# A change to a kernel

A Trainium2 kernel in raw Bass. Each change is traced through the code before it is run; then its result is given, and at the end why.

## The inputs

From the reference program:

~~~python
kernel_name = 'mk_sandwich_d2_jaxref_r8_4a3301'
~~~

The reference program's inputs, by name, type and shape:

~~~text
L0_attn_x: float32 [2, 1024, 128]
L0_attn_Wq: float32 [512, 128]
L0_attn_Wk: float32 [512, 128]
L0_attn_Wv: float32 [1024, 128]
L0_ffn_gate_w: float32 [8, 128]
L0_ffn_w1: float32 [8, 128, 128]
L0_ffn_b1: float32 [8, 128]
L0_ffn_w2: float32 [8, 128, 128]
L0_ffn_b2: float32 [8, 128]
L0_ffn_w3: float32 [8, 128, 128]
L0_ffn_b3: float32 [8, 128]
L0_ffn_sw1: float32 [256, 128]
L0_ffn_sw2: float32 [256, 128]
L0_ffn_sw3: float32 [128, 256]
L1_attn_Wq: float32 [128, 128]
L1_attn_bq: float32 [128]
L1_attn_Wk: float32 [128, 128]
L1_attn_bk: float32 [128]
L1_attn_Wv: float32 [128, 128]
L1_attn_bv: float32 [128]
L1_attn_Wo: float32 [128, 128]
L1_attn_bo: float32 [128]
L1_ffn_wqkv: float32 [2, 128, 1536]
L1_ffn_q_scale: float32 [2, 64]
L1_ffn_k_scale: float32 [2, 64]
L1_ffn_wo: float32 [2, 512, 128]
L1_ffn_ln_g: float32 [2, 128]
L1_ffn_ln_b: float32 [2, 128]
L1_ffn_w1: float32 [2, 128, 682]
L1_ffn_b1: float32 [2, 682]
L1_ffn_w2: float32 [2, 341, 128]
L1_ffn_b2: float32 [2, 128]
~~~

## The kernel

This version passes the check below. Parts that the changes do not touch are left out, as marked.

~~~python
from contextlib import ExitStack
import concourse.bass as bass
from concourse import mybir
F32 = mybir.dt.float32
BF16 = mybir.dt.bfloat16
U32 = mybir.dt.uint32
ALU = mybir.AluOpType
ACT = mybir.ActivationFunctionType
AX_X = mybir.AxisListType.X
P = 128
D = 128
BATCH, SEQ = 2, 1024
TOK = BATCH * SEQ
TILES = TOK // P
QT = SEQ // P
CH = 512
NCH = TOK // CH
# ... lines 18 to 20 left out
PAIRS = H0 // 2
E0, HE, I0 = 8, 128, 256
H1, HD1 = 16, 8
GROUPS = H1 // 4
STRIP = 32
DEPTH, H2, HD2, WIN = 2, 8, 64, 64
INNER = H2 * HD2
QK = 8.0
HID = int(D * 4 * 2 / 3)
ARENA = 15360
NPB = 4
class Chain:
    def __init__(self, eng, sem, base=0):
        self.eng, self.sem, self.base, self.n = eng, sem, base, 0
# ... lines 35 to 39 left out
    def step(self, ins):
        self.link(ins)
        self.settle()
def build(nc, a, out, UNTIL=4):
    with ExitStack() as ctx:
        def sb(name, shape, dt=F32):
            return ctx.enter_context(nc.sbuf_tensor(name, shape, dt))
        def sem(name):
            return ctx.enter_context(nc.semaphore(name))
        x_sb = sb("x_sb", [P, TILES, D])
        xn = sb("xn", [P, TILES, D])
        xT = sb("xT", [P, TOK])
        yT = sb("yT", [P, TOK])
        ident = sb("ident", [P, P])
# ... lines 54 to 58 left out
        ps = ctx.enter_context(nc.psum_tensor("ps", [P, 8, CH], F32))
        q_st = sb("q_st", [P, SEQ])
        k_st = sb("k_st", [P, SEQ])
        v_st = sb("v_st", [P, QT, 256])
        probs = sb("probs", [P, NPB, SEQ])
        probsT = sb("probsT", [P, 2, QT, CH])
        negmax = sb("negmax", [P, 2 * STRIP])
        rowsum = sb("rowsum", [P, 2 * STRIP])
        rrow = sb("rrow", [P, 2 * STRIP])
# ... lines 68 to 75 stand in the diff
        def carve(at, *shape):
            n = 1
            for x in shape:
                n *= x
            v = arena[:, at:at + n]
            if len(shape) > 1:
                names = "abcd"[:len(shape)]
                v = v.rearrange(f"p ({' '.join(names)}) -> p {' '.join(names)}",
                                **{c: x for c, x in zip(names[1:], shape[1:])})
            return v, at + n
        fnat, at = carve(0, 30, P)
        gnat = sb("gnat", [STRIP, P])
        fT, at = carve(at, E0 + 1, 3, P)
        swT, at = carve(at, 6, P)
# ... lines 90 to 92 left out
        sel_f, at = carve(at, E0, 2, P)
        sel_f = sel_f[0:STRIP]
        sel, at = carve(at, (E0 + 1) * P)
# ... lines 96 to 101 left out
        e_sel = work2[0:STRIP, 2304:2560].bitcast(BF16).rearrange("p (s n c) -> p s n c", s=2, n=2)
        ws = probsT[:, :, :, :].rearrange("p a k c -> p (a k) c")
        e_xs, e_mask, e_h, e_t3, e_t = (ws[:, 2 * i:2 * i + 2, :] for i in range(5))
        e_sg, e_sh = ws[:, 10:12, :], ws[:, 12:14, :]
        gw = probs[:, 0, :].rearrange("p (n t e) -> p n t e", t=TILES, e=E0)
# ... lines 107 to 127 stand in the diff
        M1 = [(0, P), (P, P), (2 * P, HID - 2 * P)]
        SUB = P // WIN
        w4qkv = work2[:, :].rearrange("p (l n) -> p l n", l=DEPTH)
        w4o = w0v[:, 0:4, :].rearrange("p s c -> p (s c)").rearrange("p (l n c) -> p l n c", l=DEPTH, c=P)
        b4 = sb("b4", [P, DEPTH, 9])
# ... lines 133 to 135 left out
        rot_c, at = carve(0, TILES, 2, HD2)
        rot_s, at = carve(at, TILES, 2, HD2)
        base_c, at = carve(at, QT, 2, HD2)
        base_s, at = carve(at, QT, 2, HD2)
        mask_f, at = carve(at, 2, P)
        hT, at = carve(at, WIN + TOK)
        l_qkv, at = carve(at, 3 * INNER)
        l_o, at = carve(at, 4, P)
        l_up, at = carve(at, 2 * HID)
        l_down, at = carve(at, 3, P)
        w4up, at = carve(at, DEPTH, 2 * HID)
        w4down, at = carve(at, DEPTH, 3, P)
        qk_scale, at = carve(at, DEPTH, 2, HD2)
        hq, at = carve(at, 2, P)
        hv, at = carve(at, 2, P + WIN)
# ... lines 151 to 174 left out
        s_ld_c = sem("s_ld_c")
        s_ld_z = sem("s_ld_z")
# ... lines 177 to 182 left out
        s_xT = sem("s_xT")
# ... lines 184 to 230 left out
        s_e_x3 = sem("s_e_x3")
        s_e_h = sem("s_e_h")
        s_e_t3 = sem("s_e_t3")
# ... lines 234 to 248 stand in the diff
        s_c_negmax = sem("s_c_negmax")
        s_c_exp = sem("s_c_exp")
        s_c_transA = sem("s_c_transA")
        s_c_transB = sem("s_c_transB")
        s_c_evA = sem("s_c_evA")
        s_c_evB = sem("s_c_evB")
        s_c_pv = sem("s_c_pv")
        s_c_o = sem("s_c_o")
        s_c_rr = sem("s_c_rr")
        s_c_rrp = sem("s_c_rrp")
        s_c_rT = sem("s_c_rT")
        s_c_bc = sem("s_c_bc")
        s_c_oT = sem("s_c_oT")
        s_c_bp = sem("s_c_bp")
        s_c_by = sem("s_c_by")
# ... lines 264 to 306 left out
        s_f_a = sem("s_f_a")
        s_f_ge = sem("s_f_ge")
        s_f_u = sem("s_f_u")
# ... lines 310 to 315 stand in the diff
            for b in range(BATCH):
                sp.dma_start(x_sb[:, b * QT:(b + 1) * QT, :],
                             a["L0_attn_x"][b].rearrange("(t p) d -> p t d", p=P)).then_inc(s_ld_x, 16)
            sp.dma_start(ident[:, :], a["c_ident"]).then_inc(s_ld_w0, 16)
            sp.dma_start(wnat[:, 0:4, :], a["L0_attn_Wq"].rearrange("(n p) d -> p n d", p=P)).then_inc(s_ld_w0, 16)
            sp.dma_start(wnat[:, 4:8, :], a["L0_attn_Wk"].rearrange("(n p) d -> p n d", p=P)).then_inc(s_ld_w0, 16)
            sp.dma_start(wnat[:, 8:16, :], a["L0_attn_Wv"].rearrange("(n p) d -> p n d", p=P)).then_inc(s_ld_w0, 16)
            for i, w in enumerate(("L0_ffn_w1", "L0_ffn_w2", "L0_ffn_w3")):
                sp.dma_start(fnat[:, 8 * i:8 * i + 8, :], a[w].rearrange("e h d -> h e d")).then_inc(s_ld_f, 16)
            sp.dma_start(fnat[:, 24:26, :], a["L0_ffn_sw1"].rearrange("(n p) d -> p n d", p=P)).then_inc(s_ld_f, 16)
            sp.dma_start(fnat[:, 26:28, :], a["L0_ffn_sw2"].rearrange("(n p) d -> p n d", p=P)).then_inc(s_ld_f, 16)
            sp.dma_start(fnat[:, 28:30, :], a["L0_ffn_sw3"].rearrange("d (n i) -> d n i", n=2)).then_inc(s_ld_f, 16)
            for i, w in enumerate(("L0_ffn_gate_w", "L0_ffn_b1", "L0_ffn_b2", "L0_ffn_b3")):
# ... lines 329 to 336 stand in the diff
            sp.dma_start(b3o[:, :], a["L1_attn_bo"].rearrange("(d o) -> d o", o=1)).then_inc(s_ld_c, 16)
            sp.wait_ge(s_ld_z, 1)
            for j in range(4):
# ... lines 340 to 352 stand in the diff
            sp.dma_start(mask_f, a["c_mask"]).then_inc(s_ld_r, 16)
            sp.dma_start(w4up[:, :, :], a["L1_ffn_w1"].rearrange("l d n -> d l n")).then_inc(s_ld_d, 16)
            for l in range(DEPTH):
                for m, (r, n) in enumerate(M1):
                    sp.dma_start(w4down[0:n, l, m, :], a["L1_ffn_w2"][l, r:r + n, :]).then_inc(s_ld_d, 16)
                    for part in range(2):
                        sp.dma_start(b4[0:n, l, 3 * part + m:3 * part + m + 1],
                                     a["L1_ffn_b1"][l, HID * part + r:HID * part + r + n]
                                     .rearrange("(d o) -> d o", o=1)).then_inc(s_ld_d, 16)
                for m, w in enumerate(("L1_ffn_b2", "L1_ffn_ln_g", "L1_ffn_ln_b")):
                    sp.dma_start(b4[:, l, 6 + m:7 + m], a[w][l].rearrange("(d o) -> d o", o=1)).then_inc(s_ld_d, 16)
                for m, w in enumerate(("L1_ffn_q_scale", "L1_ffn_k_scale")):
                    sp.dma_start(qk_scale[:, l, m, :], a[w][l].partition_broadcast(P)).then_inc(s_ld_d, 16)
            sp.wait_ge(s_res, UNTIL)
            for b in range(BATCH):
                sp.dma_start(out[b].rearrange("(t p) d -> p t d", p=P),
                             x_sb[:, b * QT:(b + 1) * QT, :]).then_inc(s_out, 16)
            sp.wait_ge(s_out, 16 * BATCH)
# ... lines 371 to 382 left out
        def _(pe):
# ... lines 384 to 423 left out
            def a_proj_v(b, m):
                pe.wait_ge(s_a_q, m)
                for half, done in ((0, s_a_projv0), (1, s_a_projv1)):
                    if half:
                        pe.wait_ge(s_a_k, m)
                    for i in range(4):
                        kt = 4 * half + i
# ... lines 431 to 439 left out
            with pe.Fori(0, PAIRS) as p:
                for b in range(BATCH):
                    n0 = 2 * NU * p + NU * b
                    m = 2 * p + b
                    def scores(u):
                        r, qt = R0 * (u // QT), u % QT
                        if u == 0:
                            pe.wait_ge(s_a_q, m + 1)
                            pe.wait_ge(s_a_k, m + 1)
                            pe.wait_ge(s_a_v0, m + 1)
                        elif u == 1:
                            pe.wait_ge(s_a_v1, m + 1)
                        else:
                            pe.wait_ge(s_a_exp, n0 + u - 1)
                        for n in range(2):
                            ins = pe.matmul(ps[:, 2 * (u % 2) + n, :], q_st[r:r + R0, qt * P:(qt + 1) * P],
                                            k_st[r:r + R0, n * CH:(n + 1) * CH], start=True, stop=True)
                        ins.then_inc(s_a_scores, 1)
# ... lines 458 to 572 left out
                    if k >= 1:
                        down(k - 1)
                down(2 * NCH - 1)
# ... lines 576 to 629 stand in the diff
                        pe.wait_ge(s_c_evA, n0 + u + 1)
                        for kt in range(min(4, qt + 1)):
                            ins = pe.transpose(ps[:, 4, kt * P:(kt + 1) * P],
# ... lines 633 to 692 stand in the diff
            with pe.Fori(0, DEPTH) as l:
                T0 = TILES * l
                def proj_qk(t, par):
# ... lines 696 to 704 left out
                def step(t, par):
# ... lines 706 to 817 left out
        def _(dve):
            ch = Chain(dve, s_dve)
# ... lines 820 to 835 left out
            def norm_out(k):
# ... lines 837 to 841 left out
                for t in range(TILES):
                    ch.link(dve.tensor_scalar(xn[:, t, :], ps[:, t // 4, (t % 4) * P:(t % 4 + 1) * P],
                                              mv[:, t, 0:1], rstd[:, t:t + 1], ALU.subtract, ALU.mult))
# ... lines 845 to 854 stand in the diff
            dve.sem_inc(s_a_oadd, 1)
            dve.wait_ge(s_ld_x, 16 * BATCH)
            norm_in(0)
            for g, dst in enumerate((w0q[:, 0:4, :], w0k[:, 0:4, :], w0v[:, 0:2, :], w0v[:, 2:4, :])):
                dve.wait_ge(s_w0p, g + 1)
                ch.link(dve.tensor_copy(dst, ps[:, 4 + g, :].rearrange("p (n c) -> p n c", n=dst.shape[1])))
            ch.settle()
# ... lines 862 to 884 left out
            dve.memset(yT[:, :], 0.0).then_inc(s_a_ozero, 1)
            def a_evac_k(m):
                dve.wait_ge(s_a_projk, m)
                dve.tensor_copy(k_st[:, :].rearrange("p (n c) -> p n c", n=2), ps[:, 2:4, :]).then_inc(s_a_k, 1)
# ... lines 889 to 895 left out
            with dve.Fori(0, PAIRS) as p:
                for b in range(BATCH):
# ... lines 898 to 904 left out
                    def rrecip(u):
                        dve.wait_ge(s_a_exp, n0 + u + 1)
                        dve.reciprocal(rrow[:, u:u + 1], rowsum[:, u:u + 1]).then_inc(s_a_rrow, 1)
# ... lines 908 to 966 left out
            dve.sem_inc(s_G, 1)
# ... lines 968 to 977 left out
            with dve.Fori(0, E0 // 2) as i:
# ... lines 979 to 987 left out
                for k in range(2 * NCH):
# ... lines 989 to 999 left out
                    dve.scalar_tensor_tensor(out=e_t[:, k % 2, :], in0=ps[:, 7, :], scalar=e_b[:, s, 1:2],
                                             in1=e_t3[:, k % 2, :], op0=ALU.add, op1=ALU.mult)\
# ... lines 1002 to 1004 left out
                    if k == NCH + 1:
                        e_weights(0, 2 * i + 2, s_e_wA)
            norm_out(1)
# ... lines 1008 to 1031 stand in the diff
                        dve.wait_ge(s_c_scores, n0 + u + 1)
                        if u >= 2:
                            dve.wait_ge(s_c_exp, n0 + u - 1)
                        dve.sem_inc(s_c_go, 1)
                        s2 = ps[:, 2 * (u % 2):2 * (u % 2) + 2, :].rearrange("p n c -> p (n c)")[:, 0:w]
                        dve.tensor_tensor_reduce(c_sb[:, u % 2, 0:w], s2, c_T[:, j, SEQ - w:SEQ], 1.0, -3.0e38,
                                                 ALU.add, ALU.max, cmax[:, u:u + 1]).then_inc(s_c_bias, 1)
                        dve.wait_ge(s_c_bias, n0 + u + 1)
                        dve.tensor_scalar(negmax[:, u:u + 1], cmax[:, u:u + 1], -1.0, None, ALU.mult)\
                           .then_inc(s_c_negmax, 1)
                    def copy_out(u):
                        j, qt = u % 4, u // 4
                        if qt >= 4:
                            dve.wait_ge(s_c_transB, h0 + u - CU // 2 + 1)
                            dve.tensor_copy(c_pT[:, qt % 2, j, 4:qt + 1, :],
                                            ps[:, 5, 0:(qt - 3) * P].rearrange("p (k c) -> p k c", c=P))\
                               .then_inc(s_c_evB, 1)
                    for u in range(CU):
# ... lines 1050 to 1063 stand in the diff
            ch.link(dve.tensor_copy(ident_b[:, :], ident[:, :]))
            ch.link(dve.memset(hT[:, :], 0.0))
            ch.link(dve.memset(d_kT[:, :, :, :], 0.0))
            dve.wait_ge(s_ld_r, 16 * 3)
            ch.link(dve.tensor_copy(mask_b, mask_f[:, 1:2, :].to_broadcast([P, TILES, P])))
            ch.settle()
# ... lines 1070 to 1073 left out
            dve.wait_ge(s_xT, NCH * 4)
            dve.sem_inc(s_d_init, 1)
            PER_LAYER = 42
            with dve.Fori(0, DEPTH) as l:
# ... lines 1078 to 1102 left out
                dve.sem_inc(s_d_wst, 1)
# ... lines 1104 to 1130 left out
                def step(t, par):
                    n = T0 + t
                    if exists(t, 2):
                        rotate(t + 2, par)
                    if exists(t, -1):
                        dve.wait_ge(s_d_pt, n)
                        dve.tensor_copy(d_pT[:, :, :].rearrange("p h c -> p (h c)"),
                                        ps[:, 4:6, :].rearrange("p n c -> p (n c)")).then_inc(s_d_pT, 1)
                    if exists(t, 0):
                        dve.wait_ge(s_d_s, n + 1)
                        dve.tensor_reduce(d_nm[:, par, :], ps[:, 6:8, :].rearrange("p n (h c) -> p (n h) c", c=P),
                                          AX_X, ALU.max).then_inc(s_d_nm, 1)
                        dve.wait_ge(s_d_nm, n + 1)
                        dve.tensor_scalar(d_nm8[:, par, :], d_nm[:, par, :], -QK, None, ALU.mult)\
                           .then_inc(s_d_nm8, 1)
                    if exists(t, -2):
                        dve.wait_ge(s_d_w, n - 1)
                        z = xT[:, bass.ds((t - 2) * P, P)]
                        dve.tensor_tensor(z, ps[:, 3, 0:P], z, ALU.add).then_inc(s_d_z, 1)
                    if exists(t, 3):
                        copy_hq(t + 3, 1 - par)
                    if exists(t, 1):
                        copy_hv(t + 1, 1 - par)
                    if exists(t, 0):
                        dve.wait_ge(s_d_e, n + 1)
                        dve.reciprocal(d_rr[:, par, :], d_sum[:, par, :]).then_inc(s_d_rr, 1)
# ... lines 1157 to 1202 left out
        def _(act):
# ... lines 1204 to 1223 left out
            with act.Fori(0, PAIRS) as p:
                for b in range(BATCH):
                    n0 = 2 * NU * p + NU * b
                    m = 2 * p + b
                    def soft(u):
                        act.wait_ge(s_a_negmax, n0 + u + 1)
                        if u >= NPB:
                            act.wait_ge(s_a_trans, 2 * (n0 + u - NPB) + 2)
                        s2 = ps[:, 2 * (u % 2):2 * (u % 2) + 2, :].rearrange("p n c -> p (n c)")
                        act.activation(probs[:, u % NPB, :], s2, ACT.Exp, bias=negmax[:, u:u + 1],
                                       accum_out=rowsum[:, u:u + 1]).then_inc(s_a_exp, 1)
# ... lines 1235 to 1250 left out
            act.activation(gw[:, 1], gw[:, 0], ACT.Exp).then_inc(s_gexp, 1)
            for k in range(2 * NCH):
# ... lines 1253 to 1258 left out
                if k >= 3 and k % 2 == 1:
                    c = k // 2 - 1
                    act.wait_ge(s_sh_z, c + 1)
                    act.copy(yT[:, c * CH:(c + 1) * CH], ps[:, 4 + c % 2, :]).then_inc(s_sh_y, 1)
            act.wait_ge(s_sh_z, NCH)
            act.copy(yT[:, (NCH - 1) * CH:NCH * CH], ps[:, 4 + (NCH - 1) % 2, :]).then_inc(s_sh_y, 1)
            for g in range(NCH):
                act.wait_ge(s_gTp, g + 1)
                act.copy(gT[:, g * CH:(g + 1) * CH], ps[0:STRIP, 6 + g % 2, :]).then_inc(s_gT, 1)
            with act.Fori(0, E0 // 2) as i:
                n0 = 2 * NCH * i
                def mask(k):
# ... lines 1271 to 1273 left out
                    act.copy(e_mask[:, k % 2, :], ps[:, 2, :]).then_inc(s_e_mask, 1)
                mask(0)
                for k in range(2 * NCH):
# ... lines 1277 to 1279 left out
                    act.activation(e_h[:, k % 2, :], ps[:, 3 + k % 2, :], ACT.Silu,
                                   bias=e_b[:, k // NCH, 0:1]).then_inc(s_e_h, 1)
            norm_out(1)
# ... lines 1283 to 1299 stand in the diff
                    m = 2 * g + b
                    h0 = CU // 2 * m
                    def soft(u):
                        qt = u // 4
                        w = (qt + 1) * P
                        act.wait_ge(s_c_negmax, n0 + u + 1)
                        if u >= NPB:
                            v = u - NPB
                            if v // 4 >= 4:
# ... lines 1309 to 1316 stand in the diff
                        act.wait_ge(s_c_transA, n0 + u + 1)
# ... lines 1318 to 1340 stand in the diff
                               bias=bias_y[:, 0:1]).then_inc(s_c_yc, 1)
            act.wait_ge(s_c_yc, NCH)
            act.sem_inc(s_y[2], 1)
            norm_out(2)
            norm_in(3)
            with act.Fori(0, DEPTH) as l:
# ... lines 1347 to 1351 left out
                def step(t, par):
                    n = T0 + t
                    if exists(t, 0):
                        act.wait_ge(s_d_qkt, n + 1)
                        act.copy(d_qT, ps[:, 4, :].rearrange("p (m c) -> p m c", m=4)).then_inc(s_d_qT, 1)
                        act.copy(d_kT[:, par, :, :], ps[:, 5, :].rearrange("p (m c) -> p m c", m=4))\
                           .then_inc(s_d_kT, 1)
                    if exists(t, 2):
                        square(t + 2, par)
                    if exists(t, 0):
                        act.wait_ge(s_d_vp, n + 1)
                        act.copy(d_va[:, par, :], ps[:, 2, :])
                        act.copy(d_vs[:, par, :], ps[:, 3, :]).then_inc(s_d_v, 1)
                        act.wait_ge(s_d_nm8, n + 1)
                        for h in range(H2):
                            ins = act.activation(d_p[:, par, h, :], ps[:, 6 + h // 4, (h % 4) * P:(h % 4 + 1) * P],
                                                 ACT.Exp, bias=d_nm8[:, par, h:h + 1], scale=QK,
                                                 accum_out=d_sum[:, par, h:h + 1])
                        ins.then_inc(s_d_e, 1)
                    if exists(t, -1):
                        act.wait_ge(s_d_o, n)
                        act.copy(d_o[:, 1 - par, :, :], ps[:, 2, :].rearrange("p (m c) -> p m c", m=4))\
                           .then_inc(s_d_oT, 1)
# ... lines 1375 to 1378 left out
                act.activation(sd[:, :], mv[:, :, 1], ACT.Sqrt, bias=eps_c[:, 0:1]).then_inc(s_f_sd, 1)
                for g in range(NCH):
                    act.wait_ge(s_f_xp, NCH * l + g + 1)
                    act.activation(yT[:, g * CH:(g + 1) * CH], ps[:, 4 + g, :], ACT.Identity,
                                   bias=l_b[:, 8:9], scale=l_b[:, 7:8]).then_inc(s_f_yT, 1)
                for c in range(NCH):
                    for m, (r, n) in enumerate(M1):
# ... lines 1386 to 1389 left out
                        act.activation(gbuf[0:n, c % 2, m, :], ps[0:n, m, :], ACT.Gelu,
                                       bias=l_b[0:n, 3 + m:4 + m]).then_inc(s_f_ge, 1)
            norm_out(3)
        @block.gpsimd
        def _(pool):
# ... lines 1395 to 1405 left out
            pool.sem_inc(s_e_y, 2)
            pool.wait_ge(s_sh_y, NCH)
            with pool.Fori(0, E0 // 2) as i:
                for k in range(2 * NCH):
                    c = k % NCH
                    y = yT[:, c * CH:(c + 1) * CH]
                    pool.wait_ge(s_e_t, 2 * NCH * i + k + 1)
                    pool.wait_ge(s_e_y, 2 * NCH * i + k + 2)
# ... lines 1414 to 1433 stand in the diff
                def unit_norm(t, par):
                    n = T0 + t
                    kq = d_kq[par]
                    pool.wait_ge(s_d_m, n + 1)
                    pool.tensor_tensor(kq, d_mA[:, par, :], d_mB[:, par, :], ALU.add).then_inc(s_d_add, 1)
# ... lines 1439 to 1445 left out
                def step(t, par):
                    if exists(t, 2):
                        unit_norm(t + 2, par)
                    if exists(t, 0):
                        v = d_p[:, par, :, :]
                        pool.wait_ge(s_d_rr, T0 + t + 1)
                        pool.tensor_tensor(v, v, d_rr[:, par, :].unsqueeze(2).to_broadcast([P, H2, P]), ALU.mult)\
                            .then_inc(s_d_p, 1)
# ... lines 1454 to 1456 left out
def _constants():
    import numpy as np
    f = np.float32
    c = {"c_ident": np.eye(128, dtype=f)}
    e, part, r = np.meshgrid(np.arange(E0), np.arange(2), np.arange(STRIP), indexing="ij")
    pick = np.where(part == 0, (r < 24) & (r % 8 == e), r == 24 + e).astype(f)
    c["c_sel"] = np.ascontiguousarray(np.broadcast_to(pick.transpose(2, 0, 1)[..., None], (STRIP, E0, 2, P)))
    c["c_iota8"] = np.ascontiguousarray(np.broadcast_to(np.arange(E0, dtype=f), (P, TILES, E0)))
# ... lines 1465 to 1471 stand in the diff
    pos = np.arange(SEQ, dtype=f)
    angle = pos[:, None] * (f(1.0) / np.power(f(10000.0), half / f(HD2)))[None, :]
    base = (half + f(0.4 * HD2)) / f(1.4 * HD2)
    scale = np.power(base[None, :], ((pos - SEQ // 2) / f(WIN // 2))[:, None])
    cos, sin = np.cos(angle), np.sin(angle)
    both = lambda u, v: np.concatenate([u, v], axis=1)
# ... lines 1478 to 1484 left out
_INS = [
# ... lines 1486 to 1496 left out
    "L0_ffn_b1",
    "L0_ffn_b2",
    "L0_ffn_b3",
# ... lines 1500 to 1510 stand in the diff
    "L1_ffn_w2",
    "L1_ffn_b1",
    "L1_ffn_b2",
# ... lines 1514 to 1532 left out
~~~

## The check

Each version is built for the chip and then run in the instruction-level simulator with its race detector on. The run must end, and the outputs must be finite and agree with the reference within bounds. A version can fail by a data race, a semaphore race, a deadlock, NaN or inf, wrong values, a read of memory that it has not written, or a refusal by the build. The simulator fills memory that was never written with NaN and refuses most reads of bytes that still belong to an earlier tile.

## Change 1, to the kernel above

~~~diff
--- before.py
+++ after.py
@@ -68,8 +68,8 @@
         wq_st = sb("wq_st", [P, P])
         wk_st = sb("wk_st", [P, P])
         wv_st = sb("wv_st", [P, 256])
-        w0q = sb("w0q", [P, PAIRS + 1, P])
-        w0k = sb("w0k", [P, PAIRS + 1, P])
+        w0qk = sb("w0qk", [P, 2, PAIRS + 1, P])
+        w0q, w0k = w0qk[:, 0, :, :], w0qk[:, 1, :, :]
         w0v = sb("w0v", [P, PAIRS + 1, 256])
         wnat = probsT[:, 0, :, :].rearrange("p k (n c) -> p (k n) c", c=P)[:, 0:16, :]
         arena = sb("arena", [P, ARENA])
@@ -107,21 +107,27 @@
         gmax = sb("gmax", [P, TILES])
         gsum = sb("gsum", [P, TILES])
         top_i = sb("top_i", [P, TILES, E0], U32)
-        nat3 = sb("nat3", [P, 3, P])
-        w3 = sb("w3", [P, GROUPS + 1, 3, P])
+        nat3 = sb("nat3", [P, 4, P])
+        b3n = sb("b3n", [P, 3])
         w3o = sb("w3o", [P, GROUPS, P])
-        b3 = sb("b3", [P, GROUPS + 1, 3])
         b3o = sb("b3o", [P, 1])
-        c_w = sb("c_w", [P, 3, P])
-        c_b = sb("c_b", [P, 3])
         bias_y = sb("bias_y", [P, 1])
-        slopes = sb("slopes", [P, H1])
+        slopes = sb("slopes", [P, H1 + 4])
         rel = sb("rel", [P, SEQ])
         sel_q = sb("sel_q", [STRIP, QT, P])
+        v_nat = sb("v_nat", [P, TILES, P])
+        scr = nc.dram_tensor("c_parts", (2, 3, BATCH, P, SEQ), BF16, kind="Internal").ap()
+        c_qs = [q_st[:, :].bitcast(BF16).rearrange("p (c n) -> p c n", c=2),
+                yT[:, 0:SEQ].bitcast(BF16).rearrange("p (c n) -> p c n", c=2)]
+        c_ks = [k_st[:, :].bitcast(BF16).rearrange("p (c n) -> p c n", c=2),
+                yT[:, SEQ:TOK].bitcast(BF16).rearrange("p (c n) -> p c n", c=2)]
+        c_v = v_st[:, :, :].rearrange("p a b -> p (a b)").rearrange("p (b k c) -> p b k c", b=2, k=QT)
         c_sb, at = carve(0, 2, SEQ)
         c_T, at = carve(at, 4, SEQ)
-        oT, at = carve(at, GROUPS, TOK)
-        c_o, at = carve(at, 1, SEQ)
+        c_part = arena[:, ARENA - 6 * SEQ:ARENA].bitcast(BF16).rearrange("p (w b n c) -> p w b n c", w=2, b=2, n=3)
+        oT1, at = carve(at, GROUPS + 1, SEQ)
+        oT0, at = carve(at, GROUPS, SEQ)
+        c_o = w0qk[:, :, :, :].rearrange("p a b c -> p (a b c)")[:, 0:SEQ]
         c_rT = sb("c_rT", [STRIP, P])
         cmax = sb("cmax", [P, STRIP])
         c_pT = probsT[:, :, :, :].rearrange("p a k c -> p a (k c)").rearrange("p a (j k q) -> p a j k q", j=4, k=QT)
@@ -234,15 +240,19 @@
         s_e_x2 = sem("s_e_x2")
         s_e_t = sem("s_e_t")
         s_e_y = sem("s_e_y")
-        s_c_wst = sem("s_c_wst")
-        s_c_pad = sem("s_c_pad")
         s_c_go = sem("s_c_go")
-        s_c_projq = sem("s_c_projq")
-        s_c_projk = sem("s_c_projk")
+        s_c_proj = sem("s_c_proj")
+        s_c_qe = sem("s_c_qe")
+        s_c_ke = sem("s_c_ke")
+        s_c_kr = sem("s_c_kr")
+        s_c_pq = sem("s_c_pq")
+        s_c_pk = sem("s_c_pk")
+        s_c_scr = sem("s_c_scr")
+        s_c_st = [sem(f"s_c_st{b}") for b in range(BATCH)]
         s_c_projv = sem("s_c_projv")
-        s_c_q = sem("s_c_q")
-        s_c_k = sem("s_c_k")
         s_c_v = sem("s_c_v")
+        s_c_vz = sem("s_c_vz")
+        s_c_vst = sem("s_c_vst")
         s_c_T = sem("s_c_T")
         s_c_scores = sem("s_c_scores")
         s_c_bias = sem("s_c_bias")
@@ -310,6 +320,8 @@
         s_f_y = sem("s_f_y")
         s_f_z = sem("s_f_z")
         s_d_init = sem("s_d_init")
+        STACK = 16 * 24
+        CU = 4 * QT
         block = ctx.enter_context(nc.Block())
         @block.sync
         def _(sp):
@@ -329,8 +341,10 @@
                 sp.dma_start(gnat[8 * i:8 * i + 8, :], a[w]).then_inc(s_ld_f, 16)
             sp.dma_start(sel_f[:, :, :, :], a["c_sel"]).then_inc(s_ld_f, 16)
             sp.dma_start(iota8[:, :, :], a["c_iota8"]).then_inc(s_ld_f, 16)
-            for i, w in enumerate(("L1_attn_Wq", "L1_attn_Wk", "L1_attn_Wv")):
+            for i, w in enumerate(("L1_attn_Wq", "L1_attn_Wk", "L1_attn_Wv", "L1_attn_Wo")):
                 sp.dma_start(nat3[:, i, :], a[w]).then_inc(s_ld_c, 16)
+            for i, w in enumerate(("L1_attn_bq", "L1_attn_bk", "L1_attn_bv")):
+                sp.dma_start(b3n[:, i:i + 1], a[w].rearrange("(d o) -> d o", o=1)).then_inc(s_ld_c, 16)
             sp.dma_start(slopes[:, :], a["c_slopes"]).then_inc(s_ld_c, 16)
             sp.dma_start(rel[:, :], a["c_rel"]).then_inc(s_ld_c, 16)
             sp.dma_start(sel_q[:, :, :], a["c_selq"]).then_inc(s_ld_c, 16)
@@ -340,13 +354,32 @@
                 r = STRIP * j
                 sp.dma_start(w3o[r:r + HD1, :, :],
                              a["L1_attn_Wo"].rearrange("(g j e) o -> j e g o", j=4, e=HD1)[j]).then_inc(s_ld_c, 16)
-                for i, w in enumerate(("L1_attn_bq", "L1_attn_bk", "L1_attn_bv")):
-                    sp.dma_start(b3[r:r + HD1, 0:GROUPS, i],
-                                 a[w].rearrange("(g j e) -> j e g", j=4, e=HD1)[j],
-                                 allow_slow_non_contiguous=True).then_inc(s_ld_c, 16)
             sp.wait_ge(s_y[1], 1)
             sp.dma_start(w4qkv[:, :, :], a["L1_ffn_wqkv"].rearrange("l d n -> d l n")).then_inc(s_ld_d, 16)
             sp.dma_start(w4o, a["L1_ffn_wo"].rearrange("l (n p) d -> p l n d", p=P)).then_inc(s_ld_d, 16)
+            def c_stack(g, b):
+                for j in range(4):
+                    head = bass.ds((4 * g + j) * HD1, HD1)
+                    for part, times in enumerate((3, 3, 2)):
+                        r = 64 * (j % 2) + 24 * part
+                        sp.dma_start(c_qs[b][r:r + HD1 * times, j // 2, :],
+                                     scr[0, part, b, head, :].unsqueeze(0).to_broadcast([times, HD1, SEQ]))\
+                          .then_inc(s_c_st[b], 16)
+                        sp.dma_start(c_ks[b][r:r + HD1 * times, j // 2, :], scr[1, 0:times, b, head, :])\
+                          .then_inc(s_c_st[b], 16)
+            for b in range(BATCH):
+                for w, whole in ((0, s_c_pq), (1, s_c_pk)):
+                    sp.wait_ge(whole, b + 1)
+                    sp.dma_start(scr[w, :, b, :, :].rearrange("n p c -> p n c"), c_part[:, w, b, :, :])\
+                      .then_inc(s_c_scr, 16)
+                sp.wait_ge(s_c_scr, 32 * (b + 1))
+                c_stack(0, b)
+            with sp.Fori(0, GROUPS - 1) as g:
+                for b in range(BATCH):
+                    sp.wait_ge(s_c_scores, 8 * QT * g + 4 * QT * (b + 1))
+                    sp.sem_inc(s_c_go, 1)
+                    c_stack(g + 1, b)
+            sp.sem_inc(s_c_st[0], STACK)
             sp.wait_ge(s_y[2], 1)
             sp.dma_start(base_c, a["c_rotc"].rearrange("(t p) n d -> p t n d", p=P)).then_inc(s_ld_r, 16)
             sp.dma_start(base_s, a["c_rots"].rearrange("(t p) n d -> p t n d", p=P)).then_inc(s_ld_r, 16)
@@ -576,54 +609,57 @@
             pe.wait_ge(s_y[1], 1)
             norm_out(1)
             norm_in(2)
-            def c_proj_q(b):
-                for n in range(2):
-                    ins = pe.matmul(ps[:, n, :], c_w[:, 0, :], xT[:, b * SEQ + n * CH:b * SEQ + (n + 1) * CH],
+            pe.wait_ge(s_xT, NCH * 3)
+            pe.wait_ge(s_ld_c, 16 * 15)
+            pe.matmul(ps[:, 4, 0:1], nat3[:, 3, :], b3n[:, 2:3], start=True, stop=True).then_inc(s_c_bp, 1)
+            for b in range(BATCH):
+                if b == 1:
+                    pe.wait_ge(s_c_by, 1)
+                for w in range(2):
+                    for n in range(2):
+                        ins = pe.matmul(ps[:, 4 * b + 2 * w + n, :], nat3[:, w, :],
+                                        xT[:, b * SEQ + n * CH:b * SEQ + (n + 1) * CH], start=True, stop=True)
+                    ins.then_inc(s_c_proj, 1)
+            pe.wait_ge(s_c_qe, 1)
+            pe.wait_ge(s_c_ke, 1)
+            for t in range(TILES):
+                ins = pe.matmul(ps[:, t // 4, (t % 4) * P:(t % 4 + 1) * P], xT[:, t * P:(t + 1) * P],
+                                nat3[:, 2, :], start=True, stop=True)
+            ins.then_inc(s_c_projv, 1)
+            pe.wait_ge(s_c_qe, 2)
+            pe.wait_ge(s_c_ke, 4)
+            pe.wait_ge(s_c_v, 1)
+            def c_scores(b, u):
+                r, c, qt = 64 * (u % 2), u % 4 // 2, u // 4
+                w = (qt + 1) * P
+                for n in range((w + CH - 1) // CH):
+                    e = min(w, (n + 1) * CH)
+                    ins = pe.matmul(ps[:, 2 * (u % 2) + n, 0:e - n * CH],
+                                    c_qs[b][r:r + 64, c, qt * P:(qt + 1) * P],
+                                    c_ks[b][r:r + 64, c, n * CH:e], start=True, stop=True)
+                ins.then_inc(s_c_scores, 1)
+            def c_turn_sums(f, b, h0):
+                pe.wait_ge(s_c_rr, f + 1)
+                pe.wait_ge(s_c_evB, h0 + 1)
+                pe.transpose(ps[0:STRIP, 5, 0:P], rrow[:, CU * (1 - b):CU * (2 - b)], ident[:, :])\
+                  .then_inc(s_c_rrp, 1)
+            def c_spread(f, half):
+                if half == 0:
+                    pe.wait_ge(s_c_rT, f + 1)
+                else:
+                    pe.wait_ge(s_c_oT, 2 * f + 1)
+                for i in range(4):
+                    ins = pe.matmul(ps[:, 5, i * P:(i + 1) * P], sel_q[:, 4 * half + i, :], c_rT[:, :],
                                     start=True, stop=True)
-                ins.then_inc(s_c_projq, 1)
-            def c_proj_k(b):
-                for n in range(2):
-                    ins = pe.matmul(ps[:, 2 + n, :], c_w[:, 1, :], xT[:, b * SEQ + n * CH:b * SEQ + (n + 1) * CH],
-                                    start=True, stop=True)
-                ins.then_inc(s_c_projk, 1)
-            def c_proj_v(b, m):
-                pe.wait_ge(s_c_q, m)
-                for kt in range(QT):
-                    t = b * QT + kt
-                    ins = pe.matmul(ps[:, kt // 4, (kt % 4) * P:(kt % 4 + 1) * P], xT[:, t * P:(t + 1) * P],
-                                    c_w[:, 2, :], start=True, stop=True)
-                ins.then_inc(s_c_projv, 1)
-            pe.wait_ge(s_xT, NCH * 3)
-            pe.wait_ge(s_c_wst, 1)
-            pe.wait_ge(s_ld_c, 16 * 23)
-            for g in range(GROUPS):
-                ins = pe.matmul(ps[:, 4, 0:1], w3o[:, g, :], b3[:, g, 2:3], start=(g == 0), stop=(g == GROUPS - 1))
-            ins.then_inc(s_c_bp, 1)
-            c_proj_q(0)
-            c_proj_k(0)
-            c_proj_v(0, 1)
-            pe.wait_ge(s_c_by, 1)
-            CU = 4 * QT
+                ins.then_inc(s_c_bc, 1)
+            pe.wait_ge(s_c_st[0], STACK)
+            c_scores(0, 0)
+            c_scores(0, 1)
             with pe.Fori(0, GROUPS) as g:
                 for b in range(BATCH):
                     n0 = 2 * CU * g + CU * b
                     m = 2 * g + b
                     h0 = CU // 2 * m
-                    def scores(u):
-                        r, qt = STRIP * (u % 4), u // 4
-                        if u == 0:
-                            pe.wait_ge(s_c_q, m + 1)
-                            pe.wait_ge(s_c_v, m + 1)
-                            pe.wait_ge(s_c_k, m + 1)
-                        if u >= 2:
-                            pe.wait_ge(s_c_bias, n0 + u - 1)
-                        w = (qt + 1) * P
-                        for n in range((w + CH - 1) // CH):
-                            e = min(w, (n + 1) * CH)
-                            ins = pe.matmul(ps[:, 2 * (u % 2) + n, 0:e - n * CH],
-                                            q_st[r:r + STRIP, qt * P:(qt + 1) * P],
-                                            k_st[r:r + STRIP, n * CH:e], start=True, stop=True)
-                        ins.then_inc(s_c_scores, 1)
                     def turn(u):
                         qt = u // 4
                         pe.wait_ge(s_c_exp, n0 + u + 1)
@@ -633,60 +669,63 @@
                                                probs[:, u % NPB, kt * P:(kt + 1) * P], ident[:, :])
                         ins.then_inc(s_c_transA, 1)
                         if qt >= 4:
+                            if u == CU // 2:
+                                pe.wait_ge(s_c_oT, 2 * m + 2)
                             pe.wait_ge(s_c_evB, h0 + u - CU // 2 + 1)
                             for kt in range(4, qt + 1):
                                 ins = pe.transpose(ps[:, 5, (kt - 4) * P:(kt - 3) * P],
                                                    probs[:, u % NPB, kt * P:(kt + 1) * P], ident[:, :])
                             ins.then_inc(s_c_transB, 1)
                     def weigh(qt):
+                        if qt == 0:
+                            pe.wait_ge(s_c_vst, m + 1)
                         pe.wait_ge(s_c_evA, n0 + 4 * qt + 5)
                         if qt >= 4:
                             pe.wait_ge(s_c_evB, h0 + 4 * (qt - 4) + 5)
                         pe.wait_ge(s_c_o, QT * m + qt + 1)
-                        if qt < 2:
-                            pe.wait_ge(s_c_oT, m + 1)
                         for kt in range(qt + 1):
                             for j in range(4):
                                 ins = pe.matmul(ps[STRIP * j:STRIP * j + STRIP, 6 + qt % 2, 0:P],
-                                                v_st[:, kt, STRIP * j:STRIP * j + STRIP],
+                                                c_v[:, b, kt, STRIP * j:STRIP * j + STRIP],
                                                 c_pT[:, qt % 2, j, kt, :], start=(kt == 0), stop=(kt == qt),
                                                 tile_position=(0, STRIP * j))
                         ins.then_inc(s_c_pv, 1)
                     for u in range(CU):
-                        scores(u)
+                        if u >= 2:
+                            pe.wait_ge(s_c_bias, n0 + u - 1)
+                            c_scores(b, u)
                         if u >= 3:
                             turn(u - 3)
+                        if u == 2:
+                            c_turn_sums(m, b, h0)
+                        if u == 4:
+                            c_spread(m, 0)
+                        if u == 6:
+                            c_spread(m, 1)
                         if u >= 7 and u % 4 == 3:
                             weigh((u - 7) // 4)
-                    if b == 1:
-                        pe.wait_ge(s_c_wst, g + 2)
+                    pe.wait_ge(s_c_st[1 - b], STACK * (g + 1 + b))
                     pe.wait_ge(s_c_bias, n0 + CU - 1)
-                    c_proj_q(1 - b)
+                    c_scores(1 - b, 0)
                     turn(CU - 3)
                     turn(CU - 2)
                     pe.wait_ge(s_c_bias, n0 + CU)
-                    c_proj_k(1 - b)
+                    c_scores(1 - b, 1)
                     turn(CU - 1)
                     weigh(QT - 1)
-                    pe.wait_ge(s_c_rr, m + 1)
-                    pe.wait_ge(s_c_evA, n0 + CU + 1)
-                    pe.transpose(ps[0:STRIP, 4, 0:P], rrow[:, 0:CU], ident[:, :]).then_inc(s_c_rrp, 1)
-                    c_proj_v(1 - b, m + 2)
-                    pe.wait_ge(s_c_rT, m + 1)
-                    pe.wait_ge(s_c_o, QT * (m + 1) + 2)
-                    for qt in range(QT):
-                        ins = pe.matmul(ps[:, 6 + qt // 4, (qt % 4) * P:(qt % 4 + 1) * P], sel_q[:, qt, :],
-                                        c_rT[:, :], start=True, stop=True)
-                    ins.then_inc(s_c_bc, 1)
-            pe.wait_ge(s_c_oT, 2 * GROUPS + 1)
+            m = 2 * GROUPS
+            c_turn_sums(m, 0, CU // 2 * m)
+            c_spread(m, 0)
+            c_spread(m, 1)
+            pe.wait_ge(s_c_oT, 4 * GROUPS + 2)
+            pe.wait_ge(s_c_o, QT * m + 2)
             for c in range(NCH):
                 for g in range(GROUPS):
-                    ins = pe.matmul(ps[:, 4 + c, :], w3o[:, g, :], oT[:, g, c * CH:(c + 1) * CH],
+                    o = (oT0[:, g, :], oT1[:, g + 1, :])[c // 2]
+                    ins = pe.matmul(ps[:, 4 + c, :], w3o[:, g, :], o[:, (c % 2) * CH:(c % 2 + 1) * CH],
                                     start=(g == 0), stop=(g == GROUPS - 1))
                 ins.then_inc(s_c_y, 1)
             pe.wait_ge(s_c_yc, NCH)
-            pe.wait_ge(s_c_v, 2 * GROUPS + 1)
-            pe.wait_ge(s_c_k, 2 * GROUPS + 1)
             norm_out(2)
             norm_in(3)
             pe.wait_ge(s_d_init, 1)
@@ -845,10 +884,8 @@
                 ch.settle()
                 dve.tensor_tensor(x_sb[:, :, :], x_sb[:, :, :], xn[:, :, :], ALU.add).then_inc(s_res, 1)
                 dve.wait_ge(s_res, k + 1)
-            dve.memset(w3[:, :, :, :], 0.0)
             dve.memset(w3o[:, :, :], 0.0)
-            dve.memset(b4[:, :, :], 0.0)
-            dve.memset(b3[:, :, :], 0.0).then_inc(s_ld_z, 1)
+            dve.memset(b4[:, :, :], 0.0).then_inc(s_ld_z, 1)
             dve.sem_inc(s_c_evB, 1)
             dve.memset(eps_c[:, :], EPS).then_inc(s_eps, 1)
             dve.sem_inc(s_a_evB, 1)
@@ -1008,24 +1045,40 @@
             norm_in(2)
             dve.wait_ge(s_c_bp, 1)
             dve.tensor_tensor(bias_y[:, :], ps[:, 4, 0:1], b3o[:, :], ALU.add).then_inc(s_c_by, 1)
-            def c_evac_q(m):
-                dve.wait_ge(s_c_projq, m)
-                dve.tensor_scalar(q_st[:, :].rearrange("p (n c) -> p n c", n=2), ps[:, 0:2, :], c_b[:, 0:1],
-                                  HD1 ** -0.5, ALU.add, ALU.mult).then_inc(s_c_q, 1)
-            c_evac_q(1)
-            CU = 4 * QT
-            dve.sem_inc(s_c_T, 1)
+            def c_tables(g):
+                for j in range(4):
+                    ins = dve.tensor_scalar(c_T[:, j, :], rel[:, :], slopes[:, bass.ds(4 * g + j, 1)], None, ALU.mult)
+                ins.then_inc(s_c_T, 1)
+            def c_recip(b):
+                dve.reciprocal(rrow[:, CU * (1 - b):CU * (2 - b)], rowsum[:, CU * (1 - b):CU * (2 - b)])\
+                   .then_inc(s_c_rr, 1)
+            def c_divide(f, b, g, half):
+                n = slice(half * CH, (half + 1) * CH)
+                o = oT0[:, g, n] if b else oT1[:, g, n]
+                dve.wait_ge(s_c_o, QT * f + 2)
+                dve.wait_ge(s_c_bc, 2 * f + half + 1)
+                dve.tensor_tensor(o, ps[:, 5, :], c_o[:, n], ALU.mult).then_inc(s_c_oT, 1)
+            for b in range(BATCH):
+                q = probs[:, 2 * b, :]
+                dve.wait_ge(s_c_proj, 2 * b + 1)
+                dve.tensor_scalar(q.rearrange("p (n c) -> p n c", n=2), ps[:, 4 * b:4 * b + 2, :], b3n[:, 0:1],
+                                  HD1 ** -0.5, ALU.add, ALU.mult).then_inc(s_c_qe, 1)
+                dve.wait_ge(s_c_qe, b + 1)
+                ch.step(dve.tensor_copy(c_part[:, 0, b, 0, :], q))
+                ch.step(dve.tensor_tensor(q, q, c_part[:, 0, b, 0, :], ALU.subtract))
+                ch.step(dve.tensor_copy(c_part[:, 0, b, 1, :], q))
+                dve.tensor_tensor(c_part[:, 0, b, 2, :], q, c_part[:, 0, b, 1, :], ALU.subtract).then_inc(s_c_pq, 1)
+                if b == 0:
+                    c_tables(0)
+            dve.memset(c_o, 0.0)
+            ch.step(dve.memset(rowsum[:, :], 1.0))
             with dve.Fori(0, GROUPS) as g:
                 for b in range(BATCH):
                     n0 = 2 * CU * g + CU * b
                     m = 2 * g + b
                     h0 = CU // 2 * m
                     if b == 0:
-                        for j in range(4):
-                            ins = dve.tensor_scalar(c_T[:, j, :], rel[:, :], slopes[:, bass.ds(4 * g + j, 1)], None,
-                                                    ALU.mult)
-                        ins.then_inc(s_c_T, 1)
-                        dve.wait_ge(s_c_T, g + 2)
+                        dve.wait_ge(s_c_T, g + 1)
                     def bias(u):
                         j, qt = u % 4, u // 4
                         w = (qt + 1) * P
@@ -1050,14 +1103,21 @@
                         bias(u)
                         if u >= 3:
                             copy_out(u - 3)
-                    c_evac_q(m + 2)
+                        if u == 1:
+                            dve.wait_ge(s_c_exp, n0 + 1)
+                            c_recip(b)
+                        if u == 5:
+                            c_divide(m, b, g, 0)
+                        if u == 7:
+                            c_divide(m, b, g, 1)
                     for u in range(CU - 3, CU):
                         copy_out(u)
-                    dve.wait_ge(s_c_exp, n0 + CU)
-                    dve.reciprocal(rrow[:, 0:CU], rowsum[:, 0:CU]).then_inc(s_c_rr, 1)
-                    dve.wait_ge(s_c_bc, m + 1)
-                    dve.tensor_tensor(oT[:, g, b * SEQ:(b + 1) * SEQ], ps[:, 6:8, :].rearrange("p n c -> p (n c)"),
-                                      c_o[:, 0, :], ALU.mult).then_inc(s_c_oT, 1)
+                    if b == 1:
+                        c_tables(g + 1)
+            dve.wait_ge(s_c_exp, 2 * GROUPS * CU)
+            c_recip(0)
+            c_divide(2 * GROUPS, 0, GROUPS, 0)
+            c_divide(2 * GROUPS, 0, GROUPS, 1)
             norm_out(2)
             norm_in(3)
             ch.link(dve.memset(half_c[:, :], -0.5))
@@ -1283,17 +1343,26 @@
             norm_in(2)
             act.sem_inc(s_c_evA, 1)
             act.sem_inc(s_c_o, 2)
-            def c_evac_k(m):
-                act.wait_ge(s_c_projk, m)
-                act.activation(k_st[:, :].rearrange("p (n c) -> p n c", n=2), ps[:, 2:4, :], ACT.Identity,
-                               bias=c_b[:, 1:2]).then_inc(s_c_k, 1)
-            def c_evac_v(m):
-                act.wait_ge(s_c_projv, m)
-                act.copy(v_st[:, :, 0:P].rearrange("p (n k) c -> p n k c", n=2),
-                         ps[:, 0:2, :].rearrange("p n (k c) -> p n k c", k=4)).then_inc(s_c_v, 1)
-            c_evac_k(1)
-            c_evac_v(1)
-            CU = 4 * QT
+            def c_key(b, part):
+                k = probs[:, 2 * b + 1, :]
+                if part == 0:
+                    act.wait_ge(s_c_proj, 2 * b + 2)
+                    act.activation(k.rearrange("p (n c) -> p n c", n=2), ps[:, 4 * b + 2:4 * b + 4, :], ACT.Identity,
+                                   bias=b3n[:, 1:2]).then_inc(s_c_ke, 1)
+                    act.wait_ge(s_c_ke, 3 * b + 1)
+                else:
+                    act.wait_ge(s_c_kr, 2 * b + 1)
+                act.copy(c_part[:, 1, b, part, :], k).then_inc(s_c_ke, 1)
+            def c_keep_sums(f):
+                act.wait_ge(s_c_rrp, f + 1)
+                act.copy(c_rT[:, :], ps[0:STRIP, 5, 0:P]).then_inc(s_c_rT, 1)
+            c_key(0, 0)
+            c_key(0, 1)
+            c_key(1, 0)
+            act.wait_ge(s_c_projv, 1)
+            act.copy(v_nat[:, :, :].rearrange("p (n k) c -> p n (k c)", n=4), ps[:, 0:4, :]).then_inc(s_c_v, 1)
+            c_key(1, 1)
+            act.wait_ge(s_c_kr, 4)
             with act.Fori(0, GROUPS) as g:
                 for b in range(BATCH):
                     n0 = 2 * CU * g + CU * b
@@ -1309,8 +1378,8 @@
                                 act.wait_ge(s_c_transB, h0 + v - CU // 2 + 1)
                             else:
                                 act.wait_ge(s_c_transA, n0 + v + 1)
-                        act.activation(probs[:, u % NPB, 0:w], c_sb[:, u % 2, 0:w], ACT.Exp,
-                                       bias=negmax[:, u:u + 1], accum_out=rowsum[:, u:u + 1]).then_inc(s_c_exp, 1)
+                        act.activation(probs[:, u % NPB, 0:w], c_sb[:, u % 2, 0:w], ACT.Exp, bias=negmax[:, u:u + 1],
+                                       accum_out=rowsum[:, CU * b + u:CU * b + u + 1]).then_inc(s_c_exp, 1)
                     def copy_out(u):
                         j, qt = u % 4, u // 4
                         k = min(4, qt + 1)
@@ -1318,23 +1387,24 @@
                         act.copy(c_pT[:, qt % 2, j, 0:k, :],
                                  ps[:, 4, 0:k * P].rearrange("p (k c) -> p k c", c=P)).then_inc(s_c_evA, 1)
                     def out_tile(qt):
+                        if qt == 0:
+                            act.wait_ge(s_c_oT, 2 * m + 2)
                         act.wait_ge(s_c_pv, QT * m + qt + 1)
-                        act.copy(c_o[:, 0, qt * P:(qt + 1) * P], ps[:, 6 + qt % 2, 0:P]).then_inc(s_c_o, 1)
+                        act.copy(c_o[:, qt * P:(qt + 1) * P], ps[:, 6 + qt % 2, 0:P]).then_inc(s_c_o, 1)
                     for u in range(CU):
                         if u >= 3:
                             copy_out(u - 3)
                         if u >= 8 and u % 4 == 0:
                             out_tile((u - 8) // 4)
                         soft(u)
+                        if u == 3:
+                            c_keep_sums(m)
                     copy_out(CU - 3)
                     copy_out(CU - 2)
-                    c_evac_k(m + 2)
                     copy_out(CU - 1)
                     out_tile(QT - 2)
                     out_tile(QT - 1)
-                    act.wait_ge(s_c_rrp, m + 1)
-                    act.copy(c_rT[:, :], ps[0:STRIP, 4, 0:P]).then_inc(s_c_rT, 1)
-                    c_evac_v(m + 2)
+            c_keep_sums(2 * GROUPS)
             for c in range(NCH):
                 act.wait_ge(s_c_y, c + 1)
                 act.activation(yT[:, c * CH:(c + 1) * CH], ps[:, 4 + c, :], ACT.Identity,
@@ -1414,20 +1484,28 @@
                     pool.tensor_tensor(y, y, e_t[:, k % 2, :], ALU.add).then_inc(s_e_y, 1)
             pool.wait_ge(s_e_y, E0 * NCH + 2)
             pool.sem_inc(s_y[1], 1)
-            pool.sem_inc(s_c_oT, 1)
-            pool.wait_ge(s_ld_c, 16 * 23)
-            for i in range(3):
-                ins = pool.tensor_copy(w3[:, 0:GROUPS, i, :].rearrange("p g (j e) -> p g j e", e=STRIP)[:, :, :, 0:HD1],
-                                       nat3[:, i, :].rearrange("p (g j e) -> p g j e", j=4, e=HD1))
-            ins.then_inc(s_c_pad, 1)
-            pool.wait_ge(s_c_pad, 1)
-            def c_weights(g):
-                pool.tensor_copy(c_w[:, :, :], w3[:, g, :, :])
-                pool.tensor_copy(c_b[:, :], b3[:, g, :]).then_inc(s_c_wst, 1)
-            c_weights(0)
-            with pool.Fori(0, GROUPS) as g:
-                pool.wait_ge(s_c_scores, 8 * QT * g + 4 * QT + 1)
-                c_weights(g + 1)
+            pool.memset(v_st[:, :, :], 0.0).then_inc(s_c_vz, 1)
+            for b in range(BATCH):
+                k = probs[:, 2 * b + 1, :]
+                pool.wait_ge(s_c_ke, 3 * b + 2)
+                pool.tensor_tensor(k, k, c_part[:, 1, b, 0, :], ALU.subtract).then_inc(s_c_kr, 1)
+                pool.wait_ge(s_c_ke, 3 * b + 3)
+                pool.wait_ge(s_c_kr, 2 * b + 1)
+                pool.tensor_tensor(c_part[:, 1, b, 2, :], k, c_part[:, 1, b, 1, :], ALU.subtract).then_inc(s_c_kr, 1)
+                pool.wait_ge(s_c_kr, 2 * b + 2)
+                pool.sem_inc(s_c_pk, 1)
+            def c_values(g, b):
+                pool.tensor_copy(c_v[:, b, :, :].rearrange("p k (j e) -> p k j e", j=4)[:, :, :, 0:HD1],
+                                 v_nat[:, b * QT:(b + 1) * QT, bass.ds(4 * HD1 * g, 4 * HD1)]
+                                 .rearrange("p k (j e) -> p k j e", j=4)).then_inc(s_c_vst, 1)
+            pool.wait_ge(s_c_v, 1)
+            pool.wait_ge(s_c_vz, 1)
+            c_values(0, 0)
+            c_values(0, 1)
+            with pool.Fori(0, GROUPS - 1) as g:
+                for b in range(BATCH):
+                    pool.wait_ge(s_c_pv, 2 * QT * g + QT * (b + 1))
+                    c_values(g + 1, b)
             pool.wait_ge(s_d_init, 1)
             with pool.Fori(0, DEPTH) as l:
                 T0 = TILES * l
@@ -1465,7 +1543,7 @@
     p, k = np.arange(P)[:, None], np.arange(SEQ)[None, :] - (SEQ - P)
     c["c_rel"] = np.where(k <= p, k - p, -1e32).astype(f)
     c["c_slopes"] = np.ascontiguousarray(np.broadcast_to(
-        np.power(f(2.0 ** (-8.0 / H1)), np.arange(1, H1 + 1, dtype=f)), (P, H1))).astype(f)
+        np.power(f(2.0 ** (-8.0 / H1)), np.arange(1, H1 + 5, dtype=f)), (P, H1 + 4))).astype(f)
     r, q, s = np.meshgrid(np.arange(STRIP), np.arange(QT), np.arange(P), indexing="ij")
     c["c_selq"] = ((r // 4 == q) & (r % 4 == s // STRIP)).astype(f)
     half = np.arange(0, HD2, 2, dtype=f)
@@ -1500,11 +1578,11 @@
     "L1_attn_Wq",
     "L1_attn_Wk",
     "L1_attn_Wv",
-    "L1_attn_bo",
     "L1_attn_Wo",
     "L1_attn_bq",
     "L1_attn_bk",
     "L1_attn_bv",
+    "L1_attn_bo",
     "L1_ffn_wqkv",
     "L1_ffn_wo",
     "L1_ffn_w1",
~~~

### Trace

1. The diff, hunk by hunk.
 - `w0q`/`w0k` become views of `w0qk`.
 - `nat3` grows to 4. `w3`, `b3`, `c_w`, `c_b` go. `b3n`, `v_nat`, DRAM `scr`, `c_qs`/`c_ks` over `q_st`, `k_st`, `yT`, and `c_v` over `v_st` arrive. `c_part`, `oT1`, `oT0` lie in the arena, `c_o` in `w0qk`.
 - Semaphores: six removed, eleven added; `STACK = 384`, `CU = 32`.
 - SP: weight loads, `c_stack`, the scratch round trip, a loop over groups, `sp.sem_inc(s_c_st[0], STACK)`.
 - PE: whole projections (banks 0-7), K=64 bf16 scores, row sums through bank 5, delayed normalisation.
 - DVE: q split, `c_tables`, `c_recip`, `c_divide`.
 - ACT: k split, `v_nat`, `c_keep_sums`. Pool: k residues, `c_values`. Constants: 20 slopes. `_INS` order.

2. Loads. `s_ld_c` receives 4 weights + 3 biases + slopes, rel, selq + bo + 4 `w3o` = 15, and PE waits `16 * 15`. `w3o` is zeroed before `s_ld_z`. `nat3` and `b3n` are filled whole by DMA. `nat3[:, 3, :]` as lhsT with `b3n[:, 2:3]` gives Wo.T bv, as before. Closed.

3. Space. Removed per partition: 7680 + 60 + 1536 + 12 = 9288 bytes. Added: 512 + 8192 + 12 + 16 = 8732. It shrinks. Arena: 2048 + 4096 + 5120 + 4096 = 15360, exactly ARENA. `c_part` is 12288 bf16 = 6144 words, at 9216..15360. `c_o` needs 1024 words of `w0qk`, which holds 2*(PAIRS+1)*128; `w0q[:, 0:4, :]` is written, so PAIRS is at least 3 and 1024 words exist.

4. Does `oT` overwrite `c_part` before the scratch DMA reads it? The m=0 divide writes `oT1[:, 0]` at 6144..7168, outside. The m=1 divide writes `oT0[:, 0]` at 11264..12288, inside q of b=1. It comes after m=1 scores, which follow `pe.wait_ge(s_c_st[1 - b], ...)`. That stack was issued after `sp.wait_ge(s_c_scr, 64)`. Closed.

5. Projections. b=0 uses banks 0-3, b=1 banks 4-7 after `s_c_by`. V reuses 0-3 after `s_c_qe` 1 and `s_c_ke` 1. ACT's `s_c_ke` sequence is 1,2 (k0, part 0), 3 (part 1), 4,5 (k1, part 0), 6. PE's wait for 4 is k1's evacuation. Pool waits 2,3 then 5,6, with `s_c_kr` 1,2,3,4; ACT waits 1 and 3 before part 1. No cycle. `soft(1)` overwrites `probs[:, 1]` only after `act.wait_ge(s_c_kr, 4)`.

6. Split contents. q part 0 takes rows 0..23 against k parts 0,1,2; q part 1 rows 24..47 against 0,1,2; q part 2 rows 48..63 against 0,1. That is 64 rows, all written, and the omitted product is tiny. Unit u uses r = 64*(u%2), c = u%4//2, matching the stack's j. The alternating row groups go to bank pairs 0-1 and 2-3, so row tiles do not share a bank. The stack's source has shape [3, 8, SEQ] and its destination [24, SEQ]: equal element counts. Whether the builder demands equal ranks is not settled by the printed lines.

7. Bank 5 in block m. DVE at u=1 waits exp n0+1, then `c_recip`. PE at u=2 waits `s_c_rr` m+1 and evB 16m+1, and transposes. ACT after `soft(3)` copies to `c_rT`. PE at u=4 spreads half 0; DVE at u=5 divides (oT 2m+1); PE at u=6 spreads half 1; DVE at u=7 divides (2m+2). ACT's `out_tile(0)` at u=8 waits 2m+2, and PE's first B transpose at u=16 waits the same. Each producer precedes its waiter: DVE `bias(7)` needs scores(7), issued before `weigh(0)`. Block 0 uses rowsum 1.0 and zeroed `c_o`, so its result is finite and `oT1[:, 0]` is not read.

8. Divide destinations. Block (g,1) finishes (g,0) into `oT0[g]`; block (g+1,0) finishes (g,1) into `oT1[g+1]`. The tail f=8 fills `oT1[4]`. `s_c_oT` ends at 18 = 4*GROUPS+2, and `s_c_o` at 66. Output reads `oT0[g]` and `oT1[g+1]`. Rowsum halves alternate by b. Closed.

9. Values and tables. Pool waits `s_c_pv` 16g+8(b+1), all of block (g,b), before rewriting `c_v[b]`. PE waits `s_c_vst` m+1. The zero strips come from `pool.memset` with `s_c_vz` waited. The last `c_tables(4)` reads slopes 16..19 of 20.

10. `c_stack` issues 4*3*2 = 24 DMAs, 384 per stack. Overwrite of `c_qs[b]` waits `s_c_scores` at 64g+32(b+1), the end of block (g,b). PE's waits on `s_c_st[0]`: 384 first, then at b=1 384*(g+2), so 768, 1152, 1536, 1920. For `s_c_st[1]`: 384, 768, 1152, 1536.

11. Is each increment of `s_c_st[0]` ordered after the previous wait? Stack (1,0) is issued after score 32, which follows PE's wait for 384. Stack (2,0) waits score 96, after PE's wait for 768. Stack (3,0) waits score 160, after PE's wait for 1152. The DMA increments are safe.

12. Is the last increment, `sp.sem_inc(s_c_st[0], STACK)`, ordered the same way? In its last trip (g=2, b=1) SP waits `s_c_scores` 64*2+64 = 192, issues `c_stack(3, 1)`, leaves the loop and adds 384. PE reaches score 192 at u=31 of block (2,1), and only afterwards executes its wait on `s_c_st[0]` for 384*4 = 1536. Nothing makes SP wait for that wait, or for the DMAs of stack (3,0), whose completion it never waits on. With three stacks landed the value is 1152, and 1152 + 384 = 1536 from the engine increment alone. PE's wait can thus be met with stack (3,0) not landed, and `c_scores(0, 0)` of g=3 would read `c_qs[0]` while it is being written. "DMA: Bandwidth & Descriptors" in the Trainium skill says issuing gives no completion order and that shared counts can be filled by other increments.

13. Does timing hide it? Stack (3,0) is issued a whole block earlier, so its DMAs probably land first and values come out right. The order is still not enforced: either the DMAs or SP's increment can meet 1536. On `s_c_st[1]` there is no engine increment. `s_c_go` is raised by SP and DVE but has no printed waiter.

14. Weighing. The arithmetic, aliases and bank order hold. The one fault is the dummy credit to `s_c_st[0]`, which is unordered with PE's wait for 1536. A detector that judges semaphore order should report it; one that judges only the simulated schedule may let it through. The source rank in `c_stack` is a smaller risk. The forecast is a semaphore race.

Verdict before the run: it fails with a semaphore race (chance of passing: 42 in 100).

### Result

The version failed with a semaphore race.

~~~text
SemaphoreRace: SP (I-358) increments semaphore 176:s_c_st0 from 1536 to 1920 and is not ordered after PE (I-2614)'s wait for it >= 1536, which can be met by SP (I-168) (incremented it to 1168), SP (I-173) (incremented it to 1184), SP (I-178) (incremented it to 1200), SP (I-179) (incremented it to 1216), SP (I-184) (incremented it to 1232), SP (I-185) (incremented it to 1248), SP (I-194) (incremented it to 1264), SP (I-199) (incremented it to 1280), SP (I-204) (incremented it to 1296), SP (I-205) (incremented it to 1312), SP (I-210) (incremented it to 1328), SP (I-211) (incremented it to 1344), SP (I-220) (incremented it to 1360), SP (I-225) (incremented it to 1376), SP (I-230) (incremented it to 1392), SP (I-231) (incremented it to 1408), SP (I-236) (incremented it to 1424), SP (I-237) (incremented it to 1440), SP (I-246) (incremented it to 1456), SP (I-251) (incremented it to 1472), SP 
~~~

## Trying a fix

Step 12 found this: SP (I-358), moving `s_c_st0` from 1536 to 1920, is `sp.sem_inc(s_c_st[0], STACK)`, and PE (I-2614) is the wait for 1536 in block (2,1). The message's list is cut. The repair tried orders SP behind that wait; score 193 proves it passed.

~~~diff
--- before.py
+++ after.py
@@ -380,4 +380,5 @@
                     sp.sem_inc(s_c_go, 1)
                     c_stack(g + 1, b)
+            sp.wait_ge(s_c_scores, 8 * QT * (GROUPS - 1) + 1)
             sp.sem_inc(s_c_st[0], STACK)
             sp.wait_ge(s_y[2], 1)
~~~

Before block (2,1)'s wait, `s_c_scores` is 192. The following `c_scores(1 - b, 0)` raises it to 193, so SP's credit comes after the wait for 1536, which four DMA stacks must now meet. PE needs the credit only for 1920, one group later, so no cycle forms. The new count is 8*8*3+1. The main risk is another race or wrong value that the first report hid; the traced orders elsewhere hold. Chance of passing: 85 in 100.

The patched version passed the check.

The pass confirms that ordering SP's credit behind PE's wait for 1536 ends the report, and that no further fault in the simulated check lay behind it; the patched version was not run on a chip. The patch cures the fault. It gives up no printed overlap, since SP's next step is `sp.wait_ge(s_y[2], 1)`. Another place to mend is the same line, with SP waiting for `s_c_st[0]` at `STACK * GROUPS` before its credit.

## Why change 1 failed

An increment that a wait did not count is safe when it is ordered after the wait, or after the increments that the wait counted. SP's credit was ordered after neither: its last wait, for score 192, is met before PE executes its wait for 1536, and issuing a DMA does not wait for it to land. Before the change Pool alone raised `s_c_wst`, in its own order, and `q_st` and `k_st` were filled by DVE and ACT, so no credit could stand in for DMAs in flight.

A chip could be harmed: the Trainium skill's "DMA: Bandwidth & Descriptors" says only the full count shows that data has landed, so PE could read `c_qs[0]` or `c_ks[0]` stale. The stack is issued a block earlier, so this is probably rare (not run).

The trace in hindsight. Step 12 decided the case, and it holds. Steps 10 and 11 recount correctly: 24 DMAs give 384, and stacks (1,0), (2,0), (3,0) are issued after scores 32, 96, 160, each behind the preceding wait. The result settles step 14's doubt: the checker objects although the DMAs landed first in its schedule. The patched version's pass settles step 6's doubt about the source rank in `c_stack`, since the kernel built and its values agreed.

To carry over. When a bare `sem_inc` stands in for a missing last DMA batch on a counted semaphore, check that it is ordered after the consumer's wait for the previous batch, or after the landing of the DMAs which that wait counts. Being ordered after the work that precedes the wait, or after the issue of those DMAs, is not enough.
